# A change to a kernel

A Trainium2 kernel in raw Bass. Each change is traced through the code before it is run; then its result is given, and at the end why.

## The inputs

From the reference program:

~~~python
kernel_name = 'mk_conv_preact_d2_conv_nchw192_r2_d7508c'
~~~

The reference program's inputs, by name, type and shape:

~~~text
x: float32 [8, 96, 48, 48]
L0_conv_in_proj_w: float32 [384, 96]
L0_conv_conv_w: float32 [192, 1, 3, 3]
L0_conv_conv_b: float32 [192]
L0_conv_x_proj_w: float32 [4, 44, 192]
L0_conv_dt_w: float32 [4, 192, 12]
L0_conv_dt_b: float32 [4, 192]
L0_conv_A_logs: float32 [768, 16]
L0_conv_Ds: float32 [768]
L0_conv_ln_w: float32 [192]
L0_conv_ln_b: float32 [192]
L0_conv_out_proj_w: float32 [96, 192]
L1_conv_w_qkv: float32 [288, 96]
L1_conv_w_dw: float32 [288, 1, 3, 3]
L1_conv_w_proj: float32 [96, 96]
~~~

## The kernel

This version passes the check below. Parts that the changes do not touch are left out, as marked.

~~~python
from contextlib import ExitStack
import numpy as np
import concourse.bass as bass
from concourse import mybir
F32 = mybir.dt.float32
BF16 = mybir.dt.bfloat16
ALU = mybir.AluOpType
ACT = mybir.ActivationFunctionType
C, H, W = 96, 48, 48
L = H * W
HL = L // 2
DI, DA, DB = 192, 128, 64
K, N, R = 4, 16, 12
PC = 384
NPC = L // PC
# ... lines 16 to 19 left out
SPG = TG * SPT
DSTEPS = NG * SPG
BODY = 2 * SPG
NS = NG // 2
# ... lines 24 to 27 left out
MB = L // 128
# ... lines 29 to 46 left out
STRETCHES = K * NS
# ... lines 48 to 53 left out
COPY_O, DEN_MM, DEN_LN, DEN_EXP, DIVIDE, PROJ_MM, PROJ_EV, RESIDUAL = 1, 3, 3, 4, 5, 8, 8, 16
# ... lines 55 to 83 left out
    before = {x: order[i - ring] if i >= ring else None for i, x in enumerate(order)}
# ... lines 85 to 89 left out
        self.engine, self.sem, self.base, self.count, self.n = engine, sem, b * count, count, 0
# ... lines 91 to 94 left out
    def wait(self, n=None):
# ... lines 96 to 101 left out
def build(nc, NB, a, out):
    ctx = ExitStack()
    with ctx:
        def sb(name, shape, dt=F32):
            return ctx.enter_context(nc.sbuf_tensor(name, shape, dt))
        def sem(name):
            return ctx.enter_context(nc.semaphore(name))
# ... lines 109 to 125 left out
        group_mean = sb("group_mean", [C, C])
# ... lines 127 to 130 left out
        gn_eps = sb("gn_eps", [128, 1])
        xres = sb("xres", [C, L])
# ... lines 133 to 154 left out
        f_mv = sb("f_mv", [C, 2])
        f_gn = sb("f_gn", [C, 6])
        xs = ut_buf[0][0:C, :]
# ... lines 158 to 167 left out
        yt = [hc_buf[:, 0:L], hc_buf[:, L:2 * L]]
# ... lines 169 to 184 left out
        ps = ctx.enter_context(nc.psum_tensor("ps", [128, 8, 512], F32))
# ... lines 186 to 188 left out
        xn_dram = nc.dram_tensor("xn_scratch", [NB, C, L], F32).ap()
        u_dram = nc.dram_tensor("u_scratch", [NB, 2, DI, L], F32).ap()
        xd_dram = nc.dram_tensor("xd_scratch", [NB, 2, 128, L], F32).ap()
        part_dram = nc.dram_tensor("part_scratch", [2, NG, 3, 32, L], BF16).ap()
        delta_dram = nc.dram_tensor("delta_scratch", [2, DI, L], F32).ap()
        y_dram = nc.dram_tensor("y_scratch", [2, DI, L], F32).ap()
        qk_dram = nc.dram_tensor("qk_scratch", [2, HEADS, 3, HD, L], BF16).ap()
        names = """w_loaded const_set eps_set skip_summed xr_loaded gn_stat gn_mean gn_dev gn_var
# ... lines 197 to 203 stand in the diff
            pj_done pj_ev xo_done out_stored dve_chain""".split()
        s = {n: sem(n) for n in names}
# ... lines 206 to 217 left out
        def bank(i, p=128, n=PC):
            return ps[0:p, i, 0:n]
        def rows(c):
            hf = c // (NPC // 2)
# ... lines 222 to 234 left out
        def of_batch(dram, b):
            return dram[bass.ds(b, 1)]
# ... lines 237 to 267 left out
        def job_split(engine, kidx, q, j, name, first):
# ... lines 269 to 271 left out
            def own(stage):
                engine.wait_ge(s["job_pool"], BI * NP + place(POOL_JOBS, j, stage))
            if name == "add":
                engine.wait_ge(s["job_act"], BI * NA + place(ACT_JOBS, j, "ln"))
# ... lines 276 to 297 left out
            ins.then_inc(s["job_pool"], 1)
# ... lines 299 to 301 left out
        def chunk(kk, i):
            cc = SPT - 1 - i if KS_ORDER[kk] >= 2 else i
            return slice(cc * SC, (cc + 1) * SC)
# ... lines 305 to 307 left out
        def even_count(fb):
            if isinstance(fb, int) and fb < 2:
                return 6 * fb
            return fb * 6 + 6
        def odd_count(fb):
# ... lines 313 to 318 stand in the diff
                 (conv_bias[0], "conv_b_a"), (conv_bias[1], "conv_b_b"), (x_proj[0], "x_proj_a"),
                 (x_proj[1], "x_proj_b"), (dt_proj[0], "dt_proj_a"), (dt_proj[1], "dt_proj_b"),
# ... lines 321 to 324 left out
                 (pick_channel, "pick_channel"), (sum_states, "sum_states"), (group_mean, "group_mean"),
                 (mean192, "mean192"), (head_ones, "head_ones"), (ident, "ident"), (pick_den, "pick_den")]
        W_LOADED = 16 * len(loads)
        def apart(engine):
            engine.sem_inc(passed[engine.engine], 1)
# ... lines 330 to 346 stand in the diff
            for q in range(NS):
                with engine.Fori(0, 1):
# ... lines 349 to 351 left out
        def _(sp):
# ... lines 353 to 357 left out
            def load_delta(kidx, kk, n):
# ... lines 359 to 364 left out
                if not (isinstance(kidx, int) and kidx == 0 and n < RD):
                    sp.wait_ge(s["h_ready"], kidx * DSTEPS + n - (RD - 1))
# ... lines 367 to 383 left out
            def store_y(kk, q, j0, j1):
                for j in range(j0, j1):
                    rows8 = y_dram[kk // 2, 8 * 2 * TG * q:8 * 2 * TG * (q + 1), j * YP:(j + 1) * YP]
                    src = y_acc[8 * j:8 * j + 8, 2 * TG * YP * q:2 * TG * YP * (q + 1)]
                    sp.dma_start(rows8.rearrange("(t d) r -> d t r", d=8),
                                 src.rearrange("p (t r) -> p t r", r=YP)).then_inc(s["y_stored"], 16)
            def store_delta(kidx, kk, q, j):
# ... lines 391 to 396 left out
                else:
                    for hf in range(2):
                        sp.dma_start(delta_dram[kk % 2, DA:DI, hf * HL + q * PC:hf * HL + (q + 1) * PC],
                                     d[64 * hf:64 * hf + 64, :]).then_inc(delta_stored[0], 16)
            def store_job(kidx, kk, q, j):
                BI = kidx * NS + q
                sp.wait_ge(s["job_pool"], BI * NP + place(POOL_JOBS, j, "u2"))
# ... lines 404 to 411 left out
            def load_job(b, kidx, k, q, j):
# ... lines 413 to 415 left out
                else:
                    sp.wait_ge(s["job_pool"], BI * NP + place(POOL_JOBS, 0, "times_u"))
                    apart(sp)
                    sp.wait_ge(s["dt_mm"], BI * JOBS + 2)
# ... lines 420 to 422 left out
                if j < 2:
                    cols = piece(2 * q + j)
                    sp.dma_start(job_d[:, piece(j)], d_src[r:r + R, cols]).then_inc(job_loaded[j], 16)
                    sp.dma_start(job_u[:, piece(j)], u_src[0:DA, cols]).then_inc(job_loaded[j], 16)
                else:
                    for hf in range(2):
                        cols = slice(hf * HL + q * PC, hf * HL + (q + 1) * PC)
                        sp.dma_start(job_d[:, piece(hf)], d_src[r:r + R, cols]).then_inc(job_loaded[j], 16)
                        sp.dma_start(job_u[64 * hf:64 * hf + 64, 0:PC], u_src[DA:DI, cols])\
                          .then_inc(job_loaded[j], 16)
            def front_step(fb, f, t):
                if f == 0:
                    if t == 0:
                        at_least(sp, "f_xd", fb * 12)
                        apart(sp)
                        at_least(sp, "f_uts", fb * 48)
# ... lines 439 to 445 stand in the diff
                    c, n = f - 1, fb * CHUNKS + f - 1
# ... lines 447 to 452 left out
                    if t == 20:
# ... lines 454 to 456 left out
                        sp.dma_start(dst[0:DA, piece(c)], uc[0][:, :]).then_inc(s["f_us"], 16)
                        sp.dma_start(dst[DA:DI, piece(c)], uc[1][:, :]).then_inc(s["f_us"], 16)
# ... lines 459 to 463 left out
                else:
                    if f == CHUNKS + 1 and t == 5:
# ... lines 466 to 470 left out
                        sp.dma_start(dst[0:DA, :], ut_buf[0][:, :]).then_inc(s["f_uts"], 16)
# ... lines 472 to 474 left out
                    for i in range(3):
                        if t == 10 + 6 * i:
# ... lines 477 to 479 left out
                            sp.dma_start(of_batch(xd_dram, fb)[0, 1, :, piece(c)], xd_stage[:, :])\
                              .then_inc(s["f_xds"], 16)
            def load_chunk(fb, c):
                at_least(sp, "f_in", 2 * (fb * CHUNKS + c))
                apart(sp)
# ... lines 485 to 495 stand in the diff
                    front_step(fb, c + 1, 20)
                    front_step(fb, c + 1, 23)
                front_step(fb, CHUNKS + 1, 5)
            def store_odd(fb, c):
                sp.wait_ge(s["f_xd"], fb * 12 + 6 + c + 1)
                apart(sp)
                sp.dma_start(of_batch(xd_dram, fb)[0, 1, :, piece(c)], odd_stage[c % 3]).then_inc(f_xo[c % 3], 16)
            def front_stored(fb):
                inside = isinstance(fb, int) and fb == 1
# ... lines 505 to 524 left out
            def next_keys(ab, i, c):
                sp.wait_ge(s["s_done"], (ab * STRETCHES + i) * PIECES + (c + 1) * (PIECES // SPT))
                load_keys(1, c)
            def stretch(b, kk, q, ab, more):
# ... lines 529 to 535 left out
                if same and q == 1:
                    if kk:
                        sp.wait_ge(s["hc_ready"], kidx * DSTEPS)
                    load_rep(b, kk + 1, 0)
                for t in range(BODY):
# ... lines 541 to 586 left out
                    if t == JOB_START[1] + 12 and last and same:
                        BI = (kidx + 1) * NS + q
                        sp.wait_ge(s["ubc"], kidx * DSTEPS + q * BODY + SPG)
# ... lines 590 to 594 left out
                if not last:
                    sp.wait_ge(s["ubc"], kidx * DSTEPS + (q + 1) * BODY)
                    load_st(kk, 2 * q + 3)
                elif same:
                    sp.wait_ge(s["ubc"], (kidx + 1) * DSTEPS)
                    load_st(kk + 1, 1)
                    for c in range(1, SPT):
                        sp.wait_ge(s["hc_ready"], (kidx + 1) * DSTEPS - (SPT - c))
# ... lines 603 to 617 left out
            def first_queries_keys():
                load_queries(0)
                for c in range(SPT):
# ... lines 621 to 626 stand in the diff
                front_stored(0)
                for q in range(NS):
# ... lines 629 to 660 left out
            def before_enter(b, fb):
# ... lines 662 to 664 left out
                for n in range(LEAD):
                    if n == 3:
                        if fb is not None:
# ... lines 668 to 670 left out
                        apart(sp)
                    first_deltas(b * K, 0, n)
# ... lines 673 to 689 stand in the diff
                sp.dma_start(out[bass.ds(ab, 1), :, :].rearrange("b c l -> (b c) l"), xres[:, :])\
                  .then_inc(s["out_stored"], 16)
# ... lines 692 to 712 stand in the diff
                    sp.wait_ge(part_stored[1], ((b + 1) * K + 1) * (NS * 64))
                    apart(sp)
                    sp.wait_ge(delta_stored[0], ((b + 1) * K + 1) * (NS * 48))
                    apart(sp)
# ... lines 717 to 722 stand in the diff
                    before_enter(b + 1, fb)
            def attention(ab):
# ... lines 725 to 728 left out
                for i in range(STRETCHES):
                    if i + 1 < STRETCHES:
                        sp.wait_ge(s["s_done"], (ab * STRETCHES + i) * PIECES + 1)
# ... lines 732 to 738 left out
        def _(pool):
            def front_step(fb, f, t):
                if f == 0 and 14 <= t < 17:
                    i = t - 14
                    if i == 0:
                        pool.wait_ge(s["f_std"], (fb + 1) * 2)
                        apart(pool)
                    x = xs[:, i * SC:(i + 1) * SC]
                    pool.tensor_scalar(x, x, f_gn[:, 0:1], f_gn[:, 4:5], ALU.subtract, ALU.mult)\
                        .then_inc(s["f_norm"], 1)
                if f in (1, CHUNKS) and t == 0:
                    n = fb * CHUNKS + f - 1
                    at_least(pool, "f_in", 2 * n)
                    apart(pool)
                    lo = 0 if f == 1 else 9
                    pool.memset(xc[:, lo * W:(lo + 1) * W], 0.0).then_inc(s["f_edge"], 1)
                if 2 <= f <= CHUNKS + 1 and t in (1, 2):
                    c, n = f - 2, fb * CHUNKS + f - 2
                    if t == 1:
                        pool.wait_ge(s["f_gelu"], 2 * n + 2)
                        apart(pool)
                        if c == 0:
                            pool.wait_ge(s["f_xn"], (fb + 1) * 16)
                            apart(pool)
                        dst = ut_buf[0][:, :].rearrange("p (w h) -> p h w", h=H)[:, 8 * c:8 * c + 8, :]
                        pool.tensor_copy(dst, square(uc[0][:, :])).then_inc(s["f_ut"], 1)
                    else:
                        dst = ut_buf[1][0:64, :].rearrange("p (w h) -> p h w", h=H)[:, 8 * c:8 * c + 8, :]
# ... lines 767 to 774 stand in the diff
                if c == 3:
                    front_step(fb, CHUNKS, 0)
# ... lines 777 to 781 left out
            def leftover(f, t, n):
                if t == DIVIDE:
                    pool.wait_ge(s["den_act"], f * 2)
                    pool.tensor_tensor(att_o, att_o, att_r, ALU.mult).then_inc(s["on_ready"], 1)
                if t == RESIDUAL:
                    pool.wait_ge(s["pj_ev"], f)
                    x = xres[:, bass.ds(n * PC, PC)]
                    pool.tensor_tensor(x, x, att_p, ALU.add).then_inc(s["xo_done"], 1)
            def last_leftover(ab):
                for t in (DIVIDE, RESIDUAL):
# ... lines 792 to 798 stand in the diff
                        for t in range(BODY):
                            X = kidx * DSTEPS + q * BODY + t
                            tile, v = divmod(t, SPT)
                            if first and tile == 0:
                                pool.wait_ge(rep_loaded[1][v], 16 * (kidx + 1))
                            if v == 0 and not (first and tile < 2):
                                pool.wait_ge(s["hc_used"], kidx * (NG * TG) + q * (2 * TG) + (tile - 1))
                            pool.wait_ge(s["h_ready"], X + 1)
                            pool.tensor_tensor(hc[tile % 2][:, chunk(kk, v)], h_ring[t % 2], rep_third(1, kk, v),
                                               ALU.mult).then_inc(s["hc_ready"], 1)
                            if ab is not None and not (first and kk == 0):
                                leftover(ab * STRETCHES + kk * NS + q, t, chunk_before(kk, q, first))
                            if inside and kk * NS + q < FRONT:
                                front_step(1, kk * NS + q, t)
                            if kk + 1 < K or more:
                                for when, j, _, name in POOL_JOBS:
                                    if when == t:
                                        job_split(pool, kidx + 1, q, j, name, False)
                    stretches(pool, stretch)
                if ab is not None:
                    last_leftover(ab)
# ... lines 820 to 843 left out
        def _(act):
# ... lines 845 to 850 left out
            def group_std(b):
                act.wait_ge(s["gn_var"], b + 1)
                act.activation(gn[:, 2:3], ps[0:C, 7, 1:2], ACT.Sqrt, bias=gn_eps[0:C, :]).then_inc(s["gn_std"], 1)
            def job_stage(kidx, k, q, j, name, bk, first):
                BI = kidx * NS + q
                d, m = jobs_f[j % 2]
                bias = dt_bias[j // 2][:, k:k + 1]
                def own(stage):
                    act.wait_ge(s["job_act"], BI * NA + place(ACT_JOBS, j, stage))
                if name == "abs":
                    if j == 2:
                        act.wait_ge(s["job_pool"], BI * NP + place(POOL_JOBS, 0, "u2"))
                        act.wait_ge(delta_stored[0], BI * 48 + 16)
                    elif not first:
                        act.wait_ge(s["job_pool"], BI * NP)
                        act.wait_ge(delta_stored[j], BI * (48, 16)[j])
                    act.wait_ge(s["dt_mm"], BI * JOBS + j + 1)
                    ins = act.activation(d, bank(bk), ACT.Abs, bias=bias)
                elif name == "relu":
                    ins = act.activation(m, bank(bk), ACT.Relu, bias=bias)
# ... lines 871 to 873 left out
                else:
                    own("exp")
                    ins = act.activation(d, d, ACT.Ln, bias=1.0)
                ins.then_inc(s["job_act"], 1)
            def front_step(fb, f, t):
# ... lines 879 to 885 stand in the diff
                    act.activation(f_gn[:, 4:5], f_gn[:, 2:3], ACT.Exp, scale=-0.5).then_inc(s["f_std"], 1)
                if 1 <= f <= CHUNKS:
                    c, n = f - 1, fb * CHUNKS + f - 1
                    if t in (5, 7):
# ... lines 890 to 897 left out
                        act.copy(dst, square(ps[0:p, front_bank(fb), 0:XC])).then_inc(s["f_pad"], 1)
                    if t == 13:
# ... lines 900 to 905 left out
                        act.copy(uc[0][:, :], bank(front_bank(fb))).then_inc(s["f_pre"], 1)
# ... lines 907 to 928 left out
            def front_pads(fb, c):
                n = fb * CHUNKS + c
                for i, p in ((0, 128), (1, 64)):
# ... lines 932 to 937 left out
                    act.copy(dst, square(ps[0:p, i, 0:XC])).then_inc(s["f_pad"], 1)
            def front_part(fb, c, part):
                n = fb * CHUNKS + c
                if part == "gelu":
# ... lines 942 to 951 left out
                    act.activation(uc[1][:, :], bank(3, 64), ACT.Gelu, bias=conv_bias[1][0:64, :])\
                        .then_inc(s["f_gelu"], 1)
                    act.activation(uc[0][:, :], bank(2), ACT.Gelu, bias=conv_bias[0][:, :])\
# ... lines 955 to 958 left out
                else:
# ... lines 960 to 966 stand in the diff
                    front_part(fb, c, "out")
            def project_out(fb, i):
                act.wait_ge(s["f_xp"], fb * 12 + i + 1)
                apart(act)
                if i >= CHUNKS and not (isinstance(fb, int) and fb == 1):
                    c = i - CHUNKS
                    if not (isinstance(fb, int) and fb == 0 and c < 3):
# ... lines 974 to 979 left out
                act.copy(xd_stage[:, :], bank(front_bank(fb))).then_inc(s["f_xd"], 1)
            def stretch(b, kk, q, first, ab, more, scan=True):
# ... lines 982 to 992 left out
                for t in range(BODY):
                    if scan:
                        n = kidx * DSTEPS + q * BODY + t
                        act.wait_ge(delta_loaded[t % RD], ((kidx * NS + q) * (BODY // RD) + (t // RD + 1)) * 16)
                        apart(act)
                        act.activation(da_ring[t % RD], da_ring[t % RD], ACT.Exp,
                                       scale=a_cols[:, bass.ds(q * (2 * TG) + (k * NG * TG + t // SPT), 1)])\
                            .then_inc(s["da_ready"], 1)
# ... lines 1001 to 1004 left out
                    for p in step_scores(t, scan and att_first) if att else ():
                        m, h = divmod(p, HG)
                        if h == 0 and not (att_first and m < 2):
                            act.wait_ge(s["pv_done"], f * MB + (m - 1))
# ... lines 1009 to 1015 left out
            def leftover(f, t, den_bank, proj_bank):
                if t == DEN_LN:
                    act.wait_ge(s["den_done"], f)
                    act.activation(att_r, bank(den_bank), ACT.Ln, scale=NEAR_1).then_inc(s["den_act"], 1)
                if t == DEN_EXP:
                    act.wait_ge(s["den_act"], f * 2 - 1)
                    act.activation(att_r, att_r, ACT.Exp, scale=-1.0).then_inc(s["den_act"], 1)
# ... lines 1023 to 1046 stand in the diff
                for c in range(NPC + 1):
                    if c < NPC:
# ... lines 1049 to 1062 left out
                for c in range(NPC):
# ... lines 1064 to 1069 left out
                    act.activation(zg[c % 2][1][part, :], ps[part, j + 1, 0:PC], ACT.Gelu).then_inc(s["z_act"], 1)
# ... lines 1071 to 1082 left out
                for n in range(NORMS + 1):
# ... lines 1084 to 1088 left out
                    if n:
                        x = nrt[(n - 1) % 2]
                        act.wait_ge(s["n_max"], b * NORMS + n)
                        act.activation(x, x, ACT.Ln).then_inc(s["n_ln"], 1)
# ... lines 1093 to 1102 left out
                    act.wait_ge(s["a_r1"], b * 2 + o + 1)
                    act.copy(parts[t][1], qkv[t]).then_inc(s["a_s2"], 1)
# ... lines 1105 to 1111 stand in the diff
            dve.memset(gn_eps[:, :], GN_EPS).then_inc(s["eps_set"], 1)
            dve.wait_ge(s["w_loaded"], W_LOADED)
# ... lines 1114 to 1117 left out
            def group_norm(b, chain, x):
# ... lines 1119 to 1126 left out
                dve.scalar_tensor_tensor(out=gn[:, 3:4], in0=gn[:, 1:2], scalar=gn[:, 1:2], in1=mv[:, 1:2],
                                         op0=ALU.mult, op1=ALU.add).then_inc(s["gn_dev"], 1)
# ... lines 1129 to 1132 left out
            def front_step(fb, f, t):
                if f:
                    return
                if 3 <= t < 6:
                    if t == 3:
                        dve.wait_ge(s["f_loaded"], (fb + 1) * 16)
                        apart(dve)
                    for c in (2 * (t - 3), 2 * (t - 3) + 1):
                        dve.bn_stats(f_stats[:, 6 * c:6 * c + 6], xs[:, piece(c)]).then_inc(s["f_stat"], 1)
                if t == 6:
                    dve.wait_ge(s["f_stat"], fb * 7 + 6)
                    apart(dve)
                    dve.bn_aggr(f_mv[:, :], f_stats[:, :]).then_inc(s["f_stat"], 1)
# ... lines 1146 to 1152 stand in the diff
                       .then_inc(s["f_dev"], 1)
                    dve.wait_ge(s["f_dev"], fb * 3 + 2)
                    apart(dve)
                    dve.scalar_tensor_tensor(out=f_gn[:, 3:4], in0=f_gn[:, 1:2], scalar=f_gn[:, 1:2],
                                             in1=f_mv[:, 1:2], op0=ALU.mult, op1=ALU.add)\
                       .then_inc(s["f_dev"], 1)
# ... lines 1159 to 1174 left out
            def mult_b(kidx, kk, q, t, first):
                if first and t < SPT:
                    dve.wait_ge(rep_loaded[0][t], 16 * (kidx + 1))
                dve.wait_ge(s["ubc"], kidx * DSTEPS + q * BODY + (t + 1))
                dve.tensor_tensor(u_slot(t), u_slot(t), rep_third(0, kk, t % SPT), ALU.mult)\
                   .then_inc(s["b_ready"], 1)
            def scan_chunk(kidx, kk, q, t, first):
                X = kidx * DSTEPS + q * BODY + t
                back = KS_ORDER[kk] >= 2
                dve.wait_ge(s["da_ready"], X + 1)
                if not (first and t < 2):
                    dve.wait_ge(s["hc_ready"], X - 1)
                if not (first and t == 0):
                    dve.wait_ge(s["h_ready"], X)
                dve.wait_ge(s["b_ready"], X + 1)
# ... lines 1190 to 1196 left out
                dve.tensor_tensor_scan(o, d0, d1, init, ALU.mult, ALU.add).then_inc(s["h_ready"], 1)
            def y_evacuate(kidx, q, T, add, parts_of=None):
                if parts_of is not None:
                    dve.wait_ge(s["q_stored"], (parts_of + 1) * 48)
                dve.wait_ge(s["hc_used"], kidx * NT + q * (2 * TG) + (T + 1))
                dst = y_acc[:, bass.ds(q * (2 * TG * YP) + T * YP, YP)]
                if add:
                    dve.tensor_tensor(dst, bank(BANK_Y, n=YP), dst, ALU.add).then_inc(s["y_ev"], 1)
                else:
                    dve.tensor_copy(dst, bank(BANK_Y, n=YP)).then_inc(s["y_ev"], 1)
            def leftover(f, t):
                if t == COPY_O:
                    dve.wait_ge(s["pv_done"], f * MB)
                    dve.tensor_copy(att_o, bank(BANK_PV)).then_inc(s["o_copied"], 1)
            def stretch(b, kk, q, first, ab, more, scan=True):
# ... lines 1212 to 1214 left out
                for t in range(BODY):
                    if scan:
                        mult_b(kidx, kk, q, t, first)
                        if kk == 2 and first and t == 2 * SPT:
                            dve.wait_ge(s["y_stored"], b * (2 * NS * 256) + NS * 256)
# ... lines 1220 to 1222 left out
                    if att and not att_first:
                        leftover(ab * STRETCHES + kk * NS + q, t)
                    if scan and inside and kk * NS + q < FRONT:
# ... lines 1226 to 1257 stand in the diff
                                                   op0=ALU.mult, op1=ALU.add)
                ins.then_inc(s["y_summed"], 1)
                dve.wait_ge(s["y_summed"], b + 1)
                def both(c):
                    part, cols = rows(c)
                    return ((0, slice(0, 128), y[0][:, piece(c)]), (1, part, y[1][part, cols]))
# ... lines 1264 to 1269 left out
                dve.wait_ge(s["xr_loaded"], (b + 1) * 16)
# ... lines 1271 to 1294 left out
                for n in range(NORMS + 1):
# ... lines 1296 to 1302 left out
                    if n:
                        dve.wait_ge(s["n_rt"], b * NORMS + n)
                        x = qkv[SPLIT[(n - 1) // 2]][:, ((n - 1) % 2) * HL:((n - 1) % 2 + 1) * HL]
                        dve.tensor_tensor(x, x, nrt[(n - 1) % 2], ALU.mult).then_inc(s["n_mul"], 1)
# ... lines 1307 to 1310 left out
                def values(j):
                    m0, m1 = 4 * j, min(4 * j + 4, MB)
                    dve.wait_ge(s["v_tr"], b * 5 + j + 1)
                    src = ps[:, 5 - j, 0:(m1 - m0) * C].rearrange("p (m d) -> p m d", d=HD)
                    dve.tensor_copy(v_cols[:, m0 * HEADS:m1 * HEADS, 0:HD], src).then_inc(s["v_ev"], 1)
                for o, t in enumerate(SPLIT):
                    dve.wait_ge(s["a_s1"], b * 2 + o + 1)
                    dve.tensor_tensor(qkv[t], qkv[t], parts[t][0], ALU.subtract).then_inc(s["a_r1"], 1)
                    values(o)
                for o, t in enumerate(SPLIT):
# ... lines 1321 to 1325 left out
                    dve.tensor_tensor(parts[t][2], qkv[t], parts[t][1], ALU.subtract).then_inc(s["a_s3"], 1)
# ... lines 1327 to 1335 left out
        def _(pe):
            pe.wait_ge(s["w_loaded"], W_LOADED)
            def group_stats(b):
                pe.wait_ge(s["gn_stat"], b + 1)
                pe.matmul(ps[0:C, 7, 0:1], group_mean[:, :], mv[:, 0:1], start=True, stop=True)\
                  .then_inc(s["gn_mean"], 1)
                pe.wait_ge(s["gn_dev"], b + 1)
                pe.matmul(ps[0:C, 7, 1:2], group_mean[:, :], gn[:, 3:4], start=True, stop=True)\
                  .then_inc(s["gn_var"], 1)
                pe.wait_ge(s["xn_ready"], b + 1)
            def front_step(fb, f, t):
                if f == 0:
# ... lines 1348 to 1358 stand in the diff
                    if t == 4:
                        pe.wait_ge(s["f_chunk"], (n + 1) * 16)
                        if c in (0, CHUNKS - 1):
                            pe.wait_ge(s["f_edge"], fb * 2 + (1 if c == 0 else 2))
                        if c == 0:
                            pe.wait_ge(s["f_std"], (fb + 1) * 2)
                        else:
                            pe.wait_ge(s["f_xd"], fb * 12 + c)
                        pe.matmul(bank(front_bank(fb), n=XC), in_proj[:, 0:DA], xc[:, :], start=True, stop=True)\
                          .then_inc(s["f_in"], 1)
                    if t == 6:
                        pe.wait_ge(s["f_pad"], 2 * n + 1)
                        pe.matmul(bank(front_bank(fb), 64, XC), in_proj[:, DA:DI], xc[:, :], start=True, stop=True)\
                          .then_inc(s["f_in"], 1)
                    if 8 <= t < 13:
                        if t == 8:
                            pe.wait_ge(s["f_pad"], 2 * n + 2)
                        conv_taps(fb, 0, 2 * (t - 8))
                    if 14 <= t < 19:
                        if t == 14:
                            pe.wait_ge(s["f_pre"], n - CHUNKS + 1)
                            apart(pe)
                        conv_taps(fb, 1, 2 * (t - 14))
                    if t == 21:
                        pe.wait_ge(s["f_gelu"], 2 * n + 2)
                        pe.matmul(bank(front_bank(fb)), x_proj[0][:, 0:128], uc[0][:, :], start=True, stop=False)
                        pe.matmul(bank(front_bank(fb)), x_proj[1][0:64, 0:128], uc[1][:, :], start=False, stop=True)\
                          .then_inc(s["f_xp"], 1)
                else:
                    for i in range(3):
                        if t == 6 + 6 * i:
                            odd_projection(fb, 3 * (f - CHUNKS - 1) + i)
# ... lines 1391 to 1410 left out
            def front_chunk(fb, c):
# ... lines 1412 to 1423 left out
                if c == 0:
                    pe.wait_ge(s["f_std"], (fb + 1) * 2)
                else:
                    pe.wait_ge(s["f_xd"], fb * 12 + c)
                pe.matmul(bank(BANK_Y), x_proj[0][:, 0:128], uc[0][:, :], start=True, stop=False)
# ... lines 1429 to 1436 stand in the diff
            def conv_taps(fb, i, tap0):
                p = (128, 64)[i]
                for tap in range(tap0, min(tap0 + 2, 9)):
                    ins = pe.matmul(square(bank(front_bank(fb), p)), conv_w[i][:, tap * p:(tap + 1) * p],
# ... lines 1441 to 1446 left out
            def broadcast_u(kidx, kk, q, t, first):
                X = kidx * DSTEPS + q * BODY + t
                if not (first and t < 2):
                    pe.wait_ge(s["h_ready"], X - 1)
                src = st[t // SPG][:, chunk(kk, t % SPT)]
                pe.matmul(u_slot(t, 0, 512), pick(t), src[:, 0:512], start=True, stop=True)
                pe.matmul(u_slot(t, 512, SC), pick(t), src[:, 512:SC], start=True, stop=True).then_inc(s["ubc"], 1)
            def sum_tile(kidx, q, T, i, first=False):
                if i == 0:
                    pe.wait_ge(s["hc_ready"], kidx * DSTEPS + q * BODY + (T + 1) * SPT)
                    if not (first and T == 0):
                        pe.wait_ge(s["y_ev"], kidx * NT + q * (2 * TG) + T)
# ... lines 1459 to 1462 left out
                if i == 3:
                    ins.then_inc(s["hc_used"], 1)
            def values(hg, f, m, wait_copied):
                pe.wait_ge(s["exp_done"], f * PIECES + (m + 1) * HG)
                if wait_copied:
                    pe.wait_ge(s["o_copied"], f)
                for h in range(HG):
                    ins = pe.matmul(ps[32 * h:32 * h + 13, BANK_PV, 0:PC], v_cols[:, m * HEADS + hg * HG + h, :],
                                    probs[(m % 2) * HG + h], start=(m == 0), stop=(m == MB - 1))
                ins.then_inc(s["pv_done"], 1)
            def denominators(f, bk):
                pe.wait_ge(s["o_copied"], f)
                pe.matmul(bank(bk), pick_den[:, :], att_o, start=True, stop=True).then_inc(s["den_done"], 1)
            def project(hg, f, bk):
                pe.wait_ge(s["on_ready"], f)
                pe.matmul(bank(bk, C), proj_w[:, hg * C:(hg + 1) * C], att_o, start=True, stop=True)\
                  .then_inc(s["pj_done"], 1)
# ... lines 1480 to 1489 left out
            def stretch(b, kk, q, first, ab, more, scan=True):
# ... lines 1491 to 1541 left out
                for t in range(BODY):
# ... lines 1543 to 1563 left out
                    if att and t == 0 and prev:
                        values(prev_hg, f - 1, MB - 1, False)
                    while now and next_m * HG + HG - 1 < now[0]:
                        values(hg, f, next_m, next_m == 0 and prev)
                        next_m += 1
                    for p in now[2:]:
# ... lines 1570 to 1581 stand in the diff
                for q in range(NS):
                    for j in range(JOBS):
                        if j == 2:
                            pe.wait_ge(s["job_act"], q * NA + place(ACT_JOBS, 0, "relu"))
# ... lines 1586 to 1600 stand in the diff
                def over_channels(dst, w, x, c):
                    part, cols = rows(c)
# ... lines 1603 to 1664 left out
                for j in range(5):
                    for m in range(4 * j, min(4 * j + 4, MB)):
                        col = (m % 4) * C
                        ins = pe.transpose(ps[:, 5 - j, col:col + C], qkv[2][:, m * 128:(m + 1) * 128],
# ... lines 1669 to 1671 left out
                pe.wait_ge(s["v_ones"], b + 1)
                pe.wait_ge(s["pv_zero"], b + 1)
# ... lines 1674 to 1680 stand in the diff
    import numpy as np
    import concourse.bacc as bacc
    from concourse.bass_utils import run_bass_kernel_spmd
    x = np.asarray(inputs["x"])
    NB = x.shape[0]
    w = {n.replace("L0_conv_", "").replace("L1_conv_", "l1_"): np.asarray(v) for n, v in inputs.items()}
    def cols(m):
        return m[0:DA], np.concatenate([m[DA:DI], m[DA:DI]])
# ... lines 1689 to 1745 left out
~~~

## The check

Each version is built for the chip and then run in the instruction-level simulator with its race detector on. The run must end, and the outputs must be finite and agree with the reference within bounds. A version can fail by a data race, a semaphore race, a deadlock, NaN or inf, wrong values, a read of memory that it has not written, or a refusal by the build. The simulator fills memory that was never written with NaN and refuses most reads of bytes that still belong to an earlier tile.

## Change 1, to the kernel above

~~~diff
--- before.py
+++ after.py
@@ -197,7 +197,7 @@
             gn_std xn_ready xn_loaded pads_zero tap_mult tap_added
             f_loaded f_stat f_mean f_dev f_var f_std f_norm f_xn f_edge f_chunk f_in f_pad f_conv f_pre f_gelu
             f_ut f_ut1 f_us f_uts f_xp f_xd f_xds
-            dt_mm job_act job_pool ubc da_ready b_ready h_ready hc_ready hc_used y_ev y_stored y_loaded
+            dt_mm job_act job_pool ubc da_ready b_ready h_ready hc_ready hc_used y_ev y_stored y_loaded u_loaded
             y_summed ln_mean ln_cent ln_sq ln_var ln_log ln_rstd z_mm z_act g_ready o_mm o_ev
             qkv_mm qkv_ev qkv_zero qkv_conv n_sq n_ss n_max n_ln n_rt n_mul a_s1 a_r1 a_s2 a_s3 q_stored k_stored
             v_tr v_ev v_ones pv_zero qs_loaded s_done exp_done pv_done o_copied den_done den_act on_ready
@@ -313,6 +313,12 @@
             if isinstance(fb, int) and fb == 0:
                 return 0
             return fb * 32 - 32
+        def norms_done(fb):
+            if isinstance(fb, int) and fb < 2:
+                return 3 * fb + 1
+            return fb + 3
+        def stat_bank(fb):
+            return 1 if isinstance(fb, int) and fb == 1 else 2
         def front_bank(fb):
             return 1 if isinstance(fb, int) and fb == 1 else BANK_Y
         loads = [(in_proj, "in_projT"), (conv_w[0], "conv_w_a"), (conv_w[1], "conv_w_b"),
@@ -330,17 +336,17 @@
         def batches(engine, start, enter, directions, back, attention):
             start()
             enter(0)
-            directions(0, None, True)
+            directions(0, None, True, 2)
             back(0, 2)
             with engine.Fori(1, NB - 2) as b:
                 enter(b)
-                directions(b, b - 1, True)
+                directions(b, b - 1, True, b + 2)
                 back(b, b + 2)
             enter(NB - 2)
-            directions(NB - 2, NB - 3, True)
+            directions(NB - 2, NB - 3, True, None)
             back(NB - 2, None)
             enter(NB - 1)
-            directions(NB - 1, NB - 2, False)
+            directions(NB - 1, NB - 2, False, None)
             back(NB - 1, None)
             attention(NB - 1)
         def stretches(engine, body):
@@ -439,7 +445,7 @@
                         apart(sp)
                         sp.dma_start(xs, of_batch(a["x"], fb)[0]).then_inc(s["f_loaded"], 16)
                     if t == 19:
-                        sp.wait_ge(s["f_norm"], (fb + 1) * 3)
+                        sp.wait_ge(s["f_norm"], norms_done(fb))
                         apart(sp)
                         sp.dma_start(of_batch(xn_dram, fb)[0], xs).then_inc(s["f_xn"], 16)
                 elif f <= CHUNKS:
@@ -485,11 +491,11 @@
                 lo, hi = chunk_rows(c)
                 src = of_batch(xn_dram, fb)[0, :, (8 * c - 1 + lo) * W:(8 * c - 1 + hi) * W]
                 sp.dma_start(xc[:, lo * W:hi * W], src).then_inc(s["f_chunk"], 16)
-            def front_chunks(fb):
-                front_step(fb, 0, 19)
+            def first_chunk(fb):
                 sp.wait_ge(s["f_xn"], (fb + 1) * 16)
                 apart(sp)
                 load_chunk(fb, 0)
+            def front_chunks(fb):
                 for c in range(CHUNKS):
                     if c + 1 < CHUNKS:
                         load_chunk(fb, c + 1)
@@ -621,6 +627,8 @@
                     load_keys(0, c)
             def start():
                 front_step(0, 0, 0)
+                front_step(0, 0, 19)
+                first_chunk(0)
                 front_chunks(0)
                 for c in range(CHUNKS):
                     store_odd(0, c)
@@ -673,17 +681,17 @@
                 if fb is not None:
                     for i in (4, 5):
                         store_odd(fb, i)
-            def directions(b, ab, more):
+            def directions(b, ab, more, fb):
                 for kk in range(K):
                     kidx = b * K + kk
                     if kk + 1 == K and more:
                         front_stored(b + 1)
+                        if fb is not None:
+                            front_step(fb, 0, 0)
                     stretches(sp, lambda q, first: stretch(b, kk, q, ab, more))
                     if kk % 2:
                         sp.wait_ge(s["y_ev"], (kidx + 1) * NT)
                         store_y(kk, NS - 1, 0, 16)
-                if ab is not None:
-                    store_out(ab)
             def store_out(ab):
                 sp.wait_ge(s["xo_done"], (ab + 1) * STRETCHES)
                 apart(sp)
@@ -692,21 +700,6 @@
                 sp.wait_ge(s["out_stored"], (ab + 1) * 16)
                 apart(sp)
             def back(b, fb):
-                if fb is not None:
-                    front_step(fb, 0, 0)
-                sp.wait_ge(s["y_stored"], (b + 1) * (2 * NS * 256))
-                apart(sp)
-                sp.dma_start(y[0], y_dram[0, 0:DA, :]).then_inc(s["y_loaded"], 16)
-                sp.dma_start(yt[0], y_dram[1, 0:DA, :]).then_inc(s["y_loaded"], 16)
-                for hf in range(2):
-                    p = slice(64 * hf, 64 * hf + 64)
-                    sp.dma_start(y[1][p, :], y_dram[0, DA:DI, hf * HL:(hf + 1) * HL]).then_inc(s["y_loaded"], 16)
-                    sp.dma_start(yt[1][p, :], y_dram[1, DA:DI, :]).then_inc(s["y_loaded"], 16)
-                    sp.dma_start(u[1][p, :], of_batch(u_dram, b)[0, 0, DA:DI, hf * HL:(hf + 1) * HL])\
-                      .then_inc(s["y_loaded"], 16)
-                sp.dma_start(u[0], of_batch(u_dram, b)[0, 0, 0:DA, :]).then_inc(s["y_loaded"], 16)
-                sp.dma_start(xres[:, :], a["x"][bass.ds(b, 1), :, :].rearrange("b c l -> (b c) l"))\
-                  .then_inc(s["xr_loaded"], 16)
                 if not (isinstance(b, int) and b == NB - 1):
                     sp.wait_ge(part_stored[0], ((b + 1) * K + 1) * (NS * 128))
                     apart(sp)
@@ -717,6 +710,27 @@
                     sp.wait_ge(delta_stored[1], ((b + 1) * K + 1) * (NS * 16))
                     apart(sp)
                 sp.dma_start(xn, of_batch(xn_dram, b)[0]).then_inc(s["xn_loaded"], 16)
+                if fb is not None:
+                    front_step(fb, 0, 19)
+                sp.wait_ge(s["y_stored"], (b + 1) * (2 * NS * 256))
+                apart(sp)
+                if fb is not None:
+                    first_chunk(fb)
+                sp.dma_start(y[0], y_dram[0, 0:DA, :]).then_inc(s["y_loaded"], 16)
+                sp.dma_start(yt[0], y_dram[1, 0:DA, :]).then_inc(s["y_loaded"], 16)
+                for hf in range(2):
+                    p = slice(64 * hf, 64 * hf + 64)
+                    sp.dma_start(y[1][p, :], y_dram[0, DA:DI, hf * HL:(hf + 1) * HL]).then_inc(s["y_loaded"], 16)
+                    sp.dma_start(yt[1][p, :], y_dram[1, DA:DI, :]).then_inc(s["y_loaded"], 16)
+                sp.dma_start(u[0], of_batch(u_dram, b)[0, 0, 0:DA, :]).then_inc(s["u_loaded"], 16)
+                for hf in range(2):
+                    p = slice(64 * hf, 64 * hf + 64)
+                    sp.dma_start(u[1][p, :], of_batch(u_dram, b)[0, 0, DA:DI, hf * HL:(hf + 1) * HL])\
+                      .then_inc(s["u_loaded"], 16)
+                if not (isinstance(b, int) and b == 0):
+                    store_out(b - 1)
+                sp.dma_start(xres[:, :], a["x"][bass.ds(b, 1), :, :].rearrange("b c l -> (b c) l"))\
+                  .then_inc(s["xr_loaded"], 16)
                 if fb is not None:
                     front_chunks(fb)
                 if not (isinstance(b, int) and b == NB - 1):
@@ -767,8 +781,6 @@
                         pool.tensor_copy(dst, square(uc[1][:, :])[:, :, 0:24]).then_inc(s["f_ut"], 1)
             def transpose_chunk(fb, c):
                 if c == 0:
-                    for t in (14, 15, 16):
-                        front_step(fb, 0, t)
                     front_step(fb, 1, 0)
                 for t in (1, 2):
                     front_step(fb, c + 2, t)
@@ -792,7 +804,7 @@
                     leftover((ab + 1) * STRETCHES, t, NPC - 1)
             def chunk_before(kk, q, first):
                 return (kk % 2) * NS + q - 1 if not (first and kk == 2) else NPC - 1
-            def directions(b, ab, more):
+            def directions(b, ab, more, fb):
                 for kk in range(K):
                     kidx, inside = b * K + kk, ab is None
                     def stretch(q, first):
@@ -879,7 +891,7 @@
                 if f == 0 and t == 14:
                     act.wait_ge(s["f_var"], fb + 1)
                     apart(act)
-                    act.activation(f_gn[:, 2:3], ps[0:C, front_bank(fb), 0:1], ACT.Ln, bias=gn_eps[0:C, :])\
+                    act.activation(f_gn[:, 2:3], ps[0:C, stat_bank(fb), 0:1], ACT.Ln, bias=gn_eps[0:C, :])\
                         .then_inc(s["f_std"], 1)
                     act.wait_ge(s["f_std"], fb * 2 + 1)
                     apart(act)
@@ -960,7 +972,6 @@
                     project_out(fb, c)
                     front_step(fb, c + 2, 2)
             def first_chunks(fb, chunks):
-                front_step(fb, 0, 14)
                 front_pads(fb, 0)
                 for c in range(chunks):
                     front_part(fb, c, "gelu")
@@ -1023,24 +1034,27 @@
                 if t == PROJ_EV:
                     act.wait_ge(s["pj_done"], f)
                     act.activation(att_p, bank(proj_bank, C), ACT.Copy, scale=NEAR_1).then_inc(s["pj_ev"], 1)
-            def last_leftover(ab):
+            def last_leftover(ab, fb):
                 for t in (DEN_LN, DEN_EXP, PROJ_EV):
-                    leftover((ab + 1) * STRETCHES, t, 0, 1)
+                    if t == PROJ_EV and fb is not None:
+                        front_step(fb, 0, 14)
+                    if ab is not None:
+                        leftover((ab + 1) * STRETCHES, t, 0, 1)
             def start():
                 act.preload_act_table_set(LN_EXP_TABLES)
                 act.wait_ge(s["pads_zero"], 1)
+                front_step(0, 0, 14)
                 first_chunks(0, CHUNKS)
                 for i in range(CHUNKS):
                     project_out(0, CHUNKS + i)
                 for q in range(NS):
                     for when, j, _, name in ACT_JOBS:
                         job_stage(0, KS_ORDER[0], q, j, name, 4 + j % 2, q == 0)
-            def directions(b, ab, more):
+            def directions(b, ab, more, fb):
                 act.preload_act_table_set(LN_EXP_TABLES)
                 for kk in range(K):
                     stretches(act, lambda q, first: stretch(b, kk, q, first, ab, more))
-                if ab is not None:
-                    last_leftover(ab)
+                last_leftover(ab, fb)
             def back(b, fb):
                 if fb is not None:
                     first_chunks(fb, 2)
@@ -1105,7 +1119,7 @@
             def attention(ab):
                 for kk in range(K):
                     stretches(act, lambda q, first: stretch(None, kk, q, first, ab, False, False))
-                last_leftover(ab)
+                last_leftover(ab, None)
             batches(act, start, lambda b: None, directions, back, attention)
         @block.vector
         def _(dve):
@@ -1146,7 +1160,7 @@
                 if t == 10:
                     dve.wait_ge(s["f_mean"], fb + 1)
                     apart(dve)
-                    dve.tensor_copy(f_gn[:, 0:1], ps[0:C, front_bank(fb), 0:1]).then_inc(s["f_dev"], 1)
+                    dve.tensor_copy(f_gn[:, 0:1], ps[0:C, stat_bank(fb), 0:1]).then_inc(s["f_dev"], 1)
                     dve.wait_ge(s["f_dev"], fb * 3 + 1)
                     apart(dve)
                     dve.tensor_tensor(f_gn[:, 1:2], f_mv[:, 0:1], f_gn[:, 0:1], ALU.subtract)\
@@ -1226,32 +1240,45 @@
                         front_step(1, kk * NS + q, t)
                     if scan:
                         scan_chunk(kidx, kk, q, t, first)
+            def front_norm(fb):
+                dve.wait_ge(s["f_std"], (fb + 1) * 2)
+                apart(dve)
+                dve.tensor_scalar(xs, xs, f_gn[:, 0:1], f_gn[:, 4:5], ALU.subtract, ALU.mult)\
+                   .then_inc(s["f_norm"], 1)
+            def front_sums(fb):
+                for t in range(3, 7):
+                    front_step(fb, 0, t)
             def start():
-                for t in range(BODY):
-                    front_step(0, 0, t)
+                front_sums(0)
+                front_step(0, 0, 10)
+                front_norm(0)
                 for q in range(NS):
                     for when, j, _, name in POOL_JOBS:
                         job_split(dve, 0, q, j, name, q == 0)
-            def directions(b, ab, more):
+            def directions(b, ab, more, fb):
                 for kk in range(K):
                     kidx = b * K + kk
                     stretches(dve, lambda q, first: stretch(b, kk, q, first, ab, more))
+                    if kk + 1 == K and fb is not None:
+                        front_sums(fb)
                     for T in (2 * TG - 2, 2 * TG - 1):
                         y_evacuate(kidx, NS - 1, T, kk % 2)
                 if ab is not None:
                     leftover((ab + 1) * STRETCHES, COPY_O)
+                if fb is not None:
+                    front_step(fb, 0, 10)
             def back(b, fb):
                 chain = Chain(dve, s["dve_chain"], b, DVE_CHAIN)
                 if fb is not None:
-                    for t in range(BODY):
-                        front_step(fb, 0, t)
-                dve.wait_ge(s["y_loaded"], 144 * (b + 1))
+                    front_norm(fb)
+                dve.wait_ge(s["y_loaded"], 96 * (b + 1))
                 marks = [chain.mark(dve.tensor_tensor(square(y[0]), square(y[0]), swapped(yt[0]), ALU.add))]
                 for hf in range(2):
                     p = slice(64 * hf, 64 * hf + 64)
                     x = square(y[1][p, :])
                     ins = dve.tensor_tensor(x, x, swapped(yt[1][p, :])[:, 24 * hf:24 * hf + 24, :], ALU.add)
                 marks.append(chain.mark(ins))
+                dve.wait_ge(s["u_loaded"], 48 * (b + 1))
                 for t in range(2):
                     chain.wait(marks[t])
                     ins = dve.scalar_tensor_tensor(out=y[t], in0=u[t], scalar=skip_sum[t][:, :], in1=y[t],
@@ -1348,11 +1375,11 @@
                     if t == 9:
                         pe.wait_ge(s["f_stat"], fb * 7 + 7)
                         at_least(pe, "f_xd", fb * 12)
-                        pe.matmul(ps[0:C, front_bank(fb), 0:1], group_mean[:, :], f_mv[:, 0:1], start=True, stop=True)\
+                        pe.matmul(ps[0:C, stat_bank(fb), 0:1], group_mean[:, :], f_mv[:, 0:1], start=True, stop=True)\
                           .then_inc(s["f_mean"], 1)
                     if t == 13:
                         pe.wait_ge(s["f_dev"], fb * 3 + 3)
-                        pe.matmul(ps[0:C, front_bank(fb), 0:1], group_mean[:, :], f_gn[:, 3:4], start=True, stop=True)\
+                        pe.matmul(ps[0:C, stat_bank(fb), 0:1], group_mean[:, :], f_gn[:, 3:4], start=True, stop=True)\
                           .then_inc(s["f_var"], 1)
                 elif f <= CHUNKS:
                     c, n = f - 1, fb * CHUNKS + f - 1
@@ -1429,8 +1456,6 @@
                 pe.matmul(bank(BANK_Y), x_proj[1][0:64, 0:128], uc[1][:, :], start=False, stop=True)\
                   .then_inc(s["f_xp"], 1)
             def first_chunks(fb, chunks):
-                front_step(fb, 0, 9)
-                front_step(fb, 0, 13)
                 front_in(fb, 0)
                 for c in range(chunks):
                     front_chunk(fb, c)
@@ -1570,12 +1595,21 @@
                         score(p)
                     if scan and inside and kk * NS + q < FRONT:
                         front_step(1, kk * NS + q, t)
-            def last_leftover(ab):
-                f = (ab + 1) * STRETCHES
-                values(1, f - 1, MB - 1, False)
-                denominators(f, 0)
-                project(1, f, 1)
+            def last_leftover(ab, fb):
+                f = (ab + 1) * STRETCHES if ab is not None else None
+                if ab is not None:
+                    values(1, f - 1, MB - 1, False)
+                if fb is not None:
+                    front_step(fb, 0, 9)
+                if ab is not None:
+                    denominators(f, 0)
+                if fb is not None:
+                    front_step(fb, 0, 13)
+                if ab is not None:
+                    project(1, f, 1)
             def start():
+                front_step(0, 0, 9)
+                front_step(0, 0, 13)
                 first_chunks(0, CHUNKS)
                 for c in range(CHUNKS):
                     odd_projection(0, c)
@@ -1586,15 +1620,16 @@
                         elif q:
                             pe.wait_ge(s["job_act"], q * NA)
                         job(0, KS_ORDER[0], j, q, 4 + j % 2)
-            def directions(b, ab, more):
+            def directions(b, ab, more, fb):
                 for kk in range(K):
                     stretches(pe, lambda q, first: stretch(b, kk, q, first, ab, more))
                     for n in range(8 * TG - 6, 8 * TG):
                         sum_tile(b * K + kk, NS - 1, n // 4, n % 4)
-                if ab is not None:
-                    last_leftover(ab)
+                last_leftover(ab, fb)
             def back(b, fb):
                 if fb is not None:
+                    if not (isinstance(b, int) and b == 0):
+                        pe.wait_ge(s["pj_ev"], b * STRETCHES)
                     first_chunks(fb, 2)
                     pe.wait_ge(s["f_pad"], 2 * (fb * CHUNKS + 3))
                 pe.wait_ge(s["y_summed"], b + 1)
@@ -1674,7 +1709,7 @@
             def attention(ab):
                 for kk in range(K):
                     stretches(pe, lambda q, first: stretch(None, kk, q, first, ab, False, False))
-                last_leftover(ab)
+                last_leftover(ab, None)
             batches(pe, start, lambda b: None, directions, back, attention)
 def kernel(**inputs):
     import ml_dtypes
~~~

### Trace

1. Hunks in order.
   - Names: semaphore `u_loaded` is added. Helpers `norms_done` and `stat_bank` (bank 1 for fb=1, else 2) are added.
   - `batches`: `directions` takes a fourth argument fb (2, b+2, None, None).
   - SP: the xs store waits for `norms_done(fb)`, and `first_chunk` is split off. The x load moves to the start of direction kk=3, and `store_out` moves into `back`. The `back` loads are reordered, with u on its own semaphore.
   - Pool: the three norm steps leave `transpose_chunk`.
   - ACT: step 14 moves into `last_leftover` and into `start`. It reads `stat_bank`.
   - DVE: `front_sums` and step 10 move to the end of `directions`. `front_norm` is new, and the y wait drops from 144 to 96.
   - PE: steps 9 and 13 move into `last_leftover`, and `back` gains a `pj_ev` wait.

2. Signatures. SP, Pool, ACT, DVE and PE each show `def directions(b, ab, more, fb)`. Both `attention` callers of the changed helper pass `last_leftover(ab, None)`. Pool's own `last_leftover(ab)` keeps one argument and is called with one. With ab=None and fb=2, PE sets `f` to None and uses it only under `ab is not None`. These agree.

3. Does `f_norm` reach its thresholds?
   - fb=0: DVE's `front_norm(0)` gives 1, and `norms_done(0)` is 1.
   - fb=1: Pool's t=14,15,16 inside direction 0 give three more, total 4; 3*1+1 = 4.
   - fb=2: one DVE increment gives 5; fb+3 = 5. fb=7 gives 10 on both sides.
   - Two engines now increment this semaphore. Pool's fb=1 steps wait `f_std` 4, which follows SP's load of batch 1, and that load came after SP's own `f_norm` wait. DVE's fb=2 increment follows `f_loaded` 48, which SP issues after its wait for 4. No increment can meet an earlier wait.

4. Loads. `y_loaded` now receives y[0], yt[0] and two each of y[1] and yt[1]: six DMAs, 96. `u_loaded` gets u[0] plus two halves: 48. DVE waits `96 * (b + 1)`, then `48 * (b + 1)` before `scalar_tensor_tensor` reads u. All DMAs of a group are required by the full count, so completion order among the DMA engines does not matter.

5. Can the new interleaving deadlock? Take b=1, ab=0, fb=3, f=12.
   - SP at the start of kk=3 runs `front_stored(2)` and then the x load, which needs `f_xd` 36 and `f_uts` 144, both from batch 2's earlier front.
   - DVE after its last stretch runs `front_sums(3)` (needs `f_loaded` 64), then the two y evacuations, then COPY_O.
   - PE finishes its sums, runs `values`, then step 9 (needs `f_stat` 28, already given). `denominators` needs `o_copied`, given by DVE's COPY_O.
   - DVE step 10 needs `f_mean` 4, given by PE step 9. PE step 13 needs `f_dev` 12, given by DVE step 10.
   - ACT: Ln and Exp of the denominator, then step 14 (needs `f_var` 4, given by PE step 13 before `project`), then PROJ_EV. Pool multiplies after `den_act`, and PE's `project` needs `on_ready`.
   - SP in `back` waits `f_norm`, which DVE's `front_norm` gives after `f_std`. SP's later `xo_done` wait depends on nothing SP issues afterwards.
   The order is acyclic. With b=0 the attention parts vanish and the chain 9, 10, 13, 14 remains.

6. Start. SP loads x, DVE computes sums, PE 9, DVE 10, PE 13, ACT 14, DVE `front_norm(0)`, SP stores and loads the chunk. ACT places step 14 before `first_chunks`, so PE's first in_proj result can be evacuated. It runs through.

7. PSUM bank 2. Who else may touch it at PE step 9? The broadcast slots are the suspects. PE's last `sum_tile` waits for `hc_ready` of the final step; Pool gives that after `h_ready`, so DVE's last scan has read its slot. Scores were read before `values`, which waits `exp_done` f*PIECES. The constants BANK_Y and BANK_PV are left out. The front conv already holds banks 0 to 3 alongside BANK_Y, and v transposes use banks 5 to 1 while `pv_zero` is only awaited afterwards, which fits BANK_PV lying outside bank 2. The Trainium skill's PSUM page says that two engines in one bank and quadrant at once collide: here DVE's read follows `f_mean`, PE's second write follows `f_dev`, and ACT's read follows `f_var`.

8. Banks 0 and 1 at the start of `back`. The old PE steps 9 and 13 stood after `project`, with ACT's step 14 after PROJ_EV, so `f_std` implied that bank 1 had been read. That implication is gone. The added `pe.wait_ge(s["pj_ev"], b * STRETCHES)` replaces it: b*12 equals f, and leftover f brings `pj_ev` to f. For b=0 there is no projection.

9. f_gn and xs. DVE overwrites f_gn column 0 only after `f_loaded` of that fb, which SP issued after waiting for the previous norm. ACT's columns 2 and 4 come behind `f_var`. `front_norm` waits `f_std`, which transitively covers `f_dev`, so its scalars are complete despite the pipeline. xs is stored after `norms_done`, and Pool's ut_buf[0] copy waits `f_xn`. The x load into ut_buf waits `f_uts` fb*48. Operands are [C,1] SBUF scalars on DVE, which is legal.

10. Pool's memset of xc lost the earlier `f_std` wait. It still has `at_least(pool, "f_in", 2 * n)`, so the earlier matmul reads of xc are done. Batch 1's front uses xc during a scan, so xc cannot share scan memory.

11. Moved waits. `store_out` used to put `xo_done` before the y, u and xn loads. Now those follow the `y_ev` wait of kk=3, the `part_stored`/`delta_stored` waits (for xn) and `y_stored` (for y and u). Whether y, u, xn or ut_buf share bytes with an attention buffer is in left-out lines. yt is printed as hc_buf, whose reads end with `y_ev`. Where fb exists, `f_norm` also implies `o_copied`, so probs are finished; for b=NB-2 and NB-1 that link is absent. No printed line shows an overlap.

12. Weighing. Every counter, handshake and printed hazard closes. The riskiest new access is the statistics matmul into bank 2 beside the tail of attention, closed by the last `hc_ready` wait in `sum_tile` and the `exp_done` wait in `values`. The residual risk is a hidden alias met by the earlier x load or the loads now ahead of `store_out`, which would be a data race. The forecast is that the version passes.

Verdict before the run: it passes the check (chance of passing: 69 in 100).

### Result

The version failed with a data race.

~~~text
PsumBankConflict: PSUM bank conflict (core 0): PE WRITE(ps) and the earlier Activation READ(ps) both use PSUM bank 1, partitions 0-31, and nothing orders them: the earlier instruction is Activation instruction #9336 and engine PE is only synchronized with Activation instructions through #9335.
Prior Instruction I-28396 : ACT Activation wait:S[pj_done]>=72 out=[dt.float32@job_buf_set+2688:[[3840, 96], [1, 384]]] in=[dt.float32@ps_set+512:[[4096, 96], [1, 384]], 0, 0.00048828125, 0] func=ActivationFunctionType.Copy  update:S[pj_ev]++1
Current Instruction I-64224 :  PE Matmult out=[dt.float32@ps_set+512:[[4096, 128], [1, 384]]] in=[dt.float32@st_buf_set+384:[[4608, 128], [1, 384]], dt.float32@mean192_set:[[128, 128], [1, 128]]] start_tensor_calc=True stop_tensor_calc=False tile_size=(128, 128) tile_position=(0, 0) 
~~~

## Trying a fix

The message sets PE's write of PSUM bank 1 against Activation #9336, the attention projection copy, which waits `pj_done` >= 72 and updates `pj_ev`; PE is synchronized only through #9335. Since `(ab + 1) * STRETCHES` is 72 with STRETCHES = 12, `ab` is 5 and b is 6. The PE instruction uses `mean192`, so it is likely the channel sum in `back`, after `y_summed`.

The change moved `store_out` behind the y and u loads, so `y_summed` no longer implies `xo_done` and hence `pj_ev`. Its replacement `pe.wait_ge(s["pj_ev"], b * STRETCHES)` stands under `if fb is not None`. `back(NB - 2, None)` and `back(NB - 1, None)` skip it; 72 fits the former if NB is 8.

A repair can order every nonzero batch's `back` on PE after that copy. Lifting the wait out of the `fb` test mends both calls and keeps the early loads.

~~~diff
--- before.py
+++ after.py
@@ -1628,7 +1628,7 @@
                 last_leftover(ab, fb)
             def back(b, fb):
+                if not (isinstance(b, int) and b == 0):
+                    pe.wait_ge(s["pj_ev"], b * STRETCHES)
                 if fb is not None:
-                    if not (isinstance(b, int) and b == 0):
-                        pe.wait_ge(s["pj_ev"], b * STRETCHES)
                     first_chunks(fb, 2)
                     pe.wait_ge(s["f_pad"], 2 * (fb * CHUNKS + 3))
~~~

At b = 6 PE now waits for `pj_ev` 72, the increment of the very copy named, before any write in `back`; the last batch gets the same wait. ACT gives it in `last_leftover`, after `project`, which PE has already issued, so no cycle arises and no count changes. The remaining risk is another order lost with the moved `store_out` in the last two batches, above all the xn load of the last one, which skips its store waits. Chance of passing: 82 in 100.

The patched version passed the check.

The pass confirms that the missing `pj_ev` order was the fault and that no further one shows in the check; the patched version was not run on a chip. It cures the race and keeps the early loads. In the two batches without `fb`, PE now holds its `back` work until the projection copy, as the old `xo_done` chain did. That the `mean192` matmul is the channel sum rested on left-out lines.

## Why change 1 failed

The rule is that two engines may touch one PSUM bank and quadrant only when something orders them. Before the change, that order was indirect. `store_out(ab)` ended SP's `directions`, and its `xo_done` wait followed Pool's RESIDUAL, which waits `pj_ev`. The y loads came next, then DVE's `y_summed`, then PE.

On a chip, the Trainium skill's PSUM page reports hardware errors and wrong data when two engines overlap in a bank and quadrant, and a PE write landing first would also spoil `att_p`. Whether timing brings them together: not run.

The trace in hindsight. Step 8 went wrong. It said that the added wait replaces the lost implication and checked only b=0 as the exception. It never tested fb None, although the line sits under `if fb is not None` and `batches` passes `back(NB - 2, None)` and `back(NB - 1, None)`.

It also credited only `f_std` with the old protection and missed the wider chain through the y loads. Step 11 saw that `xo_done` no longer precedes those loads and that batches NB-2 and NB-1 lack a link, but asked only about shared SBUF bytes and closed with "No printed line shows an overlap". Following the chain through to PE would have shown `pe.wait_ge(s["y_summed"], b + 1)` reached with no order behind PROJ_EV, whose bank is printed as 1. The bank of the `mean192` matmuls is not in the printed code (only the message gives it), but the missing order is. Step 12's "Every counter, handshake and printed hazard closes" falls with this.

To carry over. When a wait is moved later on one queue, follow what it ordered indirectly on other engines, PSUM banks included, and check that an explicit replacement wait runs in every batch that needs it, including those whose optional argument is None.
